# A change to a kernel

A Trainium2 kernel in raw Bass. Each change is traced through the code before it is run; then its result is given, and at the end why.

## The inputs

From the reference program:

~~~python
kernel_name = 'mk_seq_preln_d1_jaxref_r4_5c32e5'
_drawn_inputs = setup_inputs
def setup_inputs(seed: int=0):
    np.random.seed(seed)
    _w = jnp.asarray
    def _L0_attn_setup():
        import jax, jax.numpy as jnp
        import numpy as np
        B, T, D, C = (4, 2048, 256, 64)
        key = jax.random.key(seed)
        k1, k2, k3 = jax.random.split(key, 3)
        out = jax.random.normal(k1, (B, T, D), jnp.float32)
        W_write = jax.random.normal(k2, (D, D), jnp.float32) / np.float32(np.sqrt(D))
        W_read = jax.random.normal(k3, (D, D), jnp.float32) / np.float32(np.sqrt(D))
        decay = jnp.float32(4.6)
        log_alpha = jnp.log(jnp.float32(0.03))
        return {'out': out, 'W_write': W_write, 'W_read': W_read, 'decay': decay, 'log_alpha': log_alpha}
    _L0_attn_in = _L0_attn_setup()
    def _L0_ffn_setup():
        import jax, jax.numpy as jnp
        import numpy as np
        HID = 256
        INTER = 1024
        RDIM = 128
        HEADS = 4
        NUM_EXPERTS = 4096
        NUM_KEYS = 128
        TOPK = 8
        B, T = (2, 512)
        key = jax.random.key(seed)
        ks = jax.random.split(key, 8)
        s = lambda fan_in: 1.0 / np.sqrt(fan_in)
        return {'hidden_states': jax.random.normal(ks[0], (B, T, HID), jnp.float32), 'Wq': jax.random.normal(ks[1], (HEADS * RDIM, HID), jnp.float32) * s(HID), 'keys': jax.random.normal(ks[2], (HEADS, NUM_KEYS, 2, RDIM // 2), jnp.float32) * s(RDIM // 2), 'down_embed': jax.random.normal(ks[3], (NUM_EXPERTS, HID), jnp.float32) * 0.02, 'up_embed': jax.random.normal(ks[4], (NUM_EXPERTS, HID), jnp.float32) * 0.02, 'Wg': jax.random.normal(ks[5], (INTER, HID), jnp.float32) * s(HID), 'Wu': jax.random.normal(ks[6], (INTER, HID), jnp.float32) * s(HID), 'Wd': jax.random.normal(ks[7], (HID, INTER), jnp.float32) * s(INTER)}
    _L0_ffn_in = _L0_ffn_setup()
    _d = {'L0_attn_out': _L0_attn_in['out'], 'L0_attn_W_write': _L0_attn_in['W_write'], 'L0_attn_W_read': _L0_attn_in['W_read'], 'L0_attn_decay': _L0_attn_in['decay'], 'L0_attn_log_alpha': _L0_attn_in['log_alpha'], 'L0_ffn_Wq': _L0_ffn_in['Wq'], 'L0_ffn_keys': _L0_ffn_in['keys'], 'L0_ffn_down_embed': _L0_ffn_in['down_embed'], 'L0_ffn_up_embed': _L0_ffn_in['up_embed'], 'L0_ffn_Wg': _L0_ffn_in['Wg'], 'L0_ffn_Wu': _L0_ffn_in['Wu'], 'L0_ffn_Wd': _L0_ffn_in['Wd']}
    _x0 = _d['L0_attn_out']
    _d['L0_attn_out'] = jax.random.normal(jax.random.fold_in(jax.random.key(seed), 1), (8, 512, 256), dtype=_x0.dtype)
    del _x0
    return _d
def setup_inputs(seed=0):
    import zlib
    import numpy as np
    out = dict(_drawn_inputs(seed))
    spreads = {}
    factors = {'L0_ffn_Wq': 8.0, 'L0_ffn_keys': 8.0, 'L0_ffn_down_embed': 8.0, 'L0_ffn_up_embed': 8.0}
    for name, (base, spread) in spreads.items():
        noise = np.random.default_rng([zlib.crc32(name.encode()), seed]).standard_normal(out[name].shape)
        drawn = base * np.exp(spread * noise) if base else spread * noise
        out[name] = jnp.asarray(drawn.astype(out[name].dtype))
    for name, factor in factors.items():
        out[name] = (out[name] * factor).astype(out[name].dtype)
    return out
~~~

## The kernel

This version passes the check below. Parts that the changes do not touch are left out, as marked.

~~~python
from contextlib import ExitStack
import concourse.bass as bass
from concourse import mybir
ALU = mybir.AluOpType
ACT = mybir.ActivationFunctionType
F32, F16, I32, U32 = mybir.dt.float32, mybir.dt.float16, mybir.dt.int32, mybir.dt.uint32
AX_X = mybir.AxisListType.X
P = 128
NB, T, D = 8, 512, 256
NQ = T // P
KC = D // P
INTER, NIC = 1024, 1024 // P
HEADS, NK, TOPK, HALF = 4, 128, 8, 64
PAIRS = HEADS * TOPK
NE = 4096
# ... lines 16 to 19 left out
X_SCALE = 2.0 ** 10
W_SCALE = 2.0 ** 14
P_SCALE = 2.0 ** 12
RSQRT_SEED = 0x5F3759DF
EXPONENT = 0x7F800000
PIECE = 2048
NPIECE = 2 * KC * NE // PIECE
HALVES = ((0, 0), (0, 1), (1, 0))
def dense_kernel(nc, x, wwrite, wreadT, decay, log_alpha, wq, keys, emb, wg, wu, wd,
                 ident_d, diffs_d, causal_d, iota_d, rank_d, qmask_d, x2_d, tab_d, x1_d, out):
    ctx = ExitStack()
    with ctx:
        ARENA = 36400
        arena = ctx.enter_context(nc.sbuf_tensor("arena", [P, ARENA], F32))
# ... lines 34 to 41 left out
        def sem(name):
            if name not in sems:
                sems[name] = ctx.enter_context(nc.semaphore(name))
            return sems[name]
# ... lines 46 to 59 left out
        raw_gu = e.take(2 * KC * INTER)
        raw_wd = e.take(NIC * D)
        kf32 = e.take(KC * 2 * HEADS * NK)
# ... lines 63 to 68 left out
        max_piece = e.take(PIECE)
        a = Region(arena)
        xin = a.take(NQ * D).rearrange("p (q d) -> p q d", q=NQ)
        xhat = a.take(NQ * D).rearrange("p (q d) -> p q d", q=NQ)
        xT = a.take(KC * (T + 2)).rearrange("p (k t) -> p k t", k=KC)
        v_sb = a.take(NQ * D).rearrange("p (q d) -> p q d", q=NQ)
        split_piece = arena[:, 0:2 * PIECE].rearrange("p (n c) -> p n c", n=2)
# ... lines 76 to 84 left out
        wgu_s = a.take(4 * KC * INTER, F16).rearrange("p (s g k n) -> p s g k n", s=2, g=2, k=KC)
        wd_s = a.take(2 * NIC * D, F16).rearrange("p (s c d) -> p s c d", s=2, c=NIC)
        kf_s = a.take(2 * KC * 2 * HEADS * NK, F16).rearrange("p (s k n) -> p s k n", s=2, k=KC)
        sim = a.take(NQ * 8 * NK).rearrange("p (q g k) -> p q g k", q=NQ, g=8)
        h_s = a.take(2 * NIC * T, F16).rearrange("p (s c t) -> p s c t", s=2, c=NIC)
        gate = a.take(2 * T).rearrange("p (n t) -> p n t", n=2)
        h32 = a.take(2 * T).rearrange("p (n t) -> p n t", n=2)
# ... lines 92 to 118 left out
        x2_sb = c.take(2 * 2 * KC * TH, F16).rearrange("p (n s k t) -> p n s k t", n=2, s=2, k=KC)
# ... lines 120 to 122 left out
        def col(n, k=1):
            return scal[:, n:n + k]
        KF, WG, WU, WD_, DN, UP = range(6)
        mx, mxr, pw, rp, ws = (8 * n for n in range(5))
        SIM_OUT, GATE_IN, H_SCALE, MLP_OUT, Z_IN, PROB, EXP_OUT = range(40, 47)
        DEC, LA, NEG, POS, NAB, EXPN, LNN, LOGG, ALPHA = range(48, 57)
        def embs_part(m):
            down = down_s[:, m].rearrange("p k e -> p (k e)")
            upp = up_s[:, m].rearrange("p i d -> p (i d)")
            half = NPIECE // 2
            def piece(n):
# ... lines 134 to 139 stand in the diff
        x1_q = x1_d.rearrange("b (q t) d -> b t q d", t=P)
        def at(v, b):
            return v[bass.ds(b, 1)]
        block = ctx.enter_context(nc.Block())
        @block.sync
        def _(sp):
            def load_x(b):
                sp.dma_start(xin, at(x_q, b).rearrange("o t q d -> (o t) q d")).then_inc(sem("x_in"), 16)
            load_x(0)
            for dst, src in ((ident[:, :], ident_d), (ww_sb, wwrite.rearrange("(k p) d -> p k d", p=P)),
# ... lines 150 to 152 left out
                sp.dma_start(dst, src).then_inc(sem("const_in"), 16)
            sp.dma_start(wq_sb, wq.rearrange("(g n) d -> n g d", n=HALF)).then_inc(sem("wq_in"), 16)
            sp.dma_start(keys_sb, keys).then_inc(sem("wq_in"), 16)
            sp.dma_start(raw_gu[:, 0:KC * INTER], wg).then_inc(sem("mlp_in"), 16)
            sp.dma_start(raw_gu[:, KC * INTER:2 * KC * INTER], wu).then_inc(sem("mlp_in"), 16)
            sp.dma_start(raw_wd, wd).then_inc(sem("mlp_in"), 16)
            sp.dma_start(max_piece, emb[:, 0:PIECE]).then_inc(sem("piece_in"), 16)
            def prefetch(b):
                sp.wait_ge(sem("xin_used"), b + 1)
                load_x(b + 1)
# ... lines 163 to 171 stand in the diff
                    sp.dma_start(tab_d[bass.ds(b, 1), h].rearrange("o p n t -> (o p) n t"),
# ... lines 173 to 194 stand in the diff
            sp.wait_ge(sem("first_done"), 4)
            def load_tile(b, h):
                src = x2_d[bass.ds(b, 1)].rearrange("o p s k (q t) -> (o p) (s k q) t", q=NQ)[:, :, h * TQ:(h + 1) * TQ]
                sp.dma_start(x2_sb[:, h].rearrange("p s k (q t) -> p (s k q) t", q=NQ), src).then_inc(sem(f"x2_in{h}"), 16)
            def load_tab(b, h):
                sp.dma_start(tab_sb[:, h], tab_d[bass.ds(b, 1), h].rearrange("o p n t -> (o p) n t")).then_inc(sem(f"tab_in{h}"), 16)
            def rows(v, b, h, q):
                return v[bass.ds(b, 1), q * P + h * TQ:q * P + (h + 1) * TQ].rearrange("o t d -> (o t) d")
            def load_res(b, h):
                for q in range(NQ):
                    sp.dma_start(res[(q % 2) * TQ:(q % 2 + 1) * TQ, h, q // 2], rows(x1_d, b, h, q)).then_inc(sem(f"res_in{h}"), 16)
            def store(b, h):
                sp.wait_ge(sem("fin"), 4 * b + 2 * h + 2)
                for q in range(NQ):
                    sp.dma_start(rows(out, b, h, q), fin[(q % 2) * TQ:(q % 2 + 1) * TQ, h, q // 2]).then_inc(sem(f"stored{h}"), 16)
# ... lines 210 to 233 left out
        def _(pe):
# ... lines 235 to 255 left out
            def t1(b):
                transpose_rows(xhat, b, 0, "xhat", "t1_full")
            def values_scores(b):
# ... lines 259 to 273 left out
            def reads(b):
# ... lines 275 to 283 left out
            def t2(b):
                transpose_rows(x2n, b, 5, "x2n", "t2_full")
            def similarities(b):
                pe.wait_ge(sem("x2_lo"), 2 * b + 2)
                for q in range(NQ):
                    for n in range(2):
                        pe.wait_ge(sem(f"sim_free{n}"), (6 - n) * b + q)
                        last = three(bank[2 + n][:, :], lambda s, k: x2s[:, s, k, q * P:(q + 1) * P],
                                     lambda s, k: kf_s[:, s, k, n * 512:(n + 1) * 512])
                        last.then_inc(sem("sim_full"), 1)
            def three(dst, stat, mov, ks=KC):
# ... lines 295 to 300 left out
            def mlp_up(b, c):
                pe.wait_ge(sem(f"mlp_free{c % 2}"), 4 * b + c // 2)
                for g in range(2):
                    last = three(bank[4 + 2 * (c % 2) + g][:, :], lambda s, k: wgu_s[:, s, g, k, c * P:(c + 1) * P],
                                 lambda s, k: x2s[:, s, k])
                last.then_inc(sem("gu_full"), 1)
# ... lines 307 to 313 stand in the diff
                                     lambda s, k: wd_s[:, s, k, :], ks=NIC)
                    last.then_inc(sem("down_full"), 1)
# ... lines 316 to 322 stand in the diff
            pe.wait_ge(sem("wc"), 1)
            t1(0)
# ... lines 325 to 351 stand in the diff
            pe.wait_ge(sem("first_done"), 4)
            def z(b, h, s):
                pe.wait_ge(sem(f"z_free{s % 2}"), 16 * b + 8 * h + s // 2)
# ... lines 355 to 385 left out
            def tile(b, h, rest):
                for s in range(16):
                    n, m = divmod(s + 2, 16)
                    if n <= rest:
                        z(*after(b, h, n), m)
                    if n + 1 <= rest:
                        scatter(*after(b, h, n + 1), m)
                    up(b, h, s)
            for s in range(18):
# ... lines 395 to 401 stand in the diff
            tile(NB - 1, 1, 0)
        @block.scalar
        def _(act):
            def copy(dst, src, scale=1.0):
                return act.activation(dst, src, ACT.Copy, scale=scale)
# ... lines 407 to 413 left out
            copy(wc.rearrange("p k d -> p (k d)"), bank[0][:, :], col(ALPHA)).then_inc(sem("wc"), 1)
            act.wait_ge(sem("scal_chain"), 4)
            act.activation(decay_tab, diffs, ACT.Exp, scale=col(LOGG)).then_inc(sem("act_scal"), 1)
            def xT_out(b):
                for k in range(KC):
                    act.wait_ge(sem("t1_full"), 2 * b + k + 1)
                    copy(xT[:, k, 1:1 + T], bank[k][:, :]).then_inc(sem("xT"), 1)
                    act.wait_ge(sem("xT"), 2 * b + k + 1)
                    act.sem_inc(sem(f"att_free{k}"), 1)
            def v_out(b):
                for n in range(2):
                    act.wait_ge(sem("v_full"), 2 * b + n + 1)
                    copy(v_sb[:, 2 * n:2 * n + 2].rearrange("p q d -> p (q d)"), bank[n][:, :]).then_inc(sem("v"), 1)
                    act.wait_ge(sem("v"), 2 * b + n + 1)
                    act.sem_inc(sem(f"att_free{n}"), 1)
            def x2_hi(b):
                act.wait_ge(sem("x2_out"), 16 * b)
                for k in range(KC):
                    act.wait_ge(sem("t2_full"), 2 * b + k + 1)
                    act.activation(x2s[:, 0, k], bank[k][:, :], ACT.Copy, scale=X_SCALE).then_inc(sem("x2_hi"), 1)
            def sim_out(b, q):
                for n in range(2):
                    act.wait_ge(sem("sim_full"), 8 * b + 2 * q + n + 1)
                    if n == 0 and q == 0:
                        act.wait_ge(sem("topped"), NQ * b)
                    copy(sim[:, q, 4 * n:4 * n + 4].rearrange("p g k -> p (g k)"), bank[2 + n][:, :],
                         col(SIM_OUT)).then_inc(sem("sim"), 1)
                    act.wait_ge(sem("sim"), 8 * b + 2 * q + n + 1)
                    act.sem_inc(sem(f"sim_free{n}"), 1)
            def silu_gate(b, c):
                act.wait_ge(sem("gu_full"), NIC * b + c + 1)
                act.wait_ge(sem(f"mlp_free{c % 2}"), 4 * b + c // 2)
                act.activation(gate[:, c % 2], bank[4 + 2 * (c % 2)][:, :], ACT.Silu, scale=col(GATE_IN)).then_inc(sem("gate"), 1)
            def h_hi(b, c):
                act.wait_ge(sem("h32"), NIC * b + c + 1)
                act.wait_ge(sem("down_full"), 2 * b)
                copy(h_s[:, 0, c], h32[:, c % 2]).then_inc(sem("h_hi"), 1)
            def exp_scores(b):
                act.wait_ge(sem("esub"), b + 1)
                act.activation(esub, esub, ACT.Exp).then_inc(sem("exped"), 1)
            def tab_hi(b):
                act.wait_ge(sem("tab_full"), b + 1)
                act.wait_ge(sem("tab_out"), 32 * b)
                act.activation(tab16[:, 0:2], bank[2][:, 0:2 * P].rearrange("p (n h t) -> p n h t", n=2, h=2),
                               ACT.Copy).then_inc(sem("tab_ij"), 1)
                act.activation(tab16[:, 2], bank[2][:, 2 * P:3 * P].rearrange("p (h t) -> p h t", h=2),
                               ACT.Copy, scale=P_SCALE).then_inc(sem("tab_hi"), 1)
            act.wait_ge(sem("kf_full"), 1)
            for k in range(4):
                copy(kf32[:, k * 512:(k + 1) * 512], bank[4 + k][:, :]).then_inc(sem("kf32"), 1)
            xT_out(0)
# ... lines 465 to 506 stand in the diff
            def silu_of(b, h, s):
                act.wait_ge(sem("z"), 32 * b + 16 * h + s + 1)
                act.wait_ge(sem(f"s_free{s % 2}"), 16 * b + 8 * h + s // 2)
                act.activation(silu_z[:, s % 2], bank[s % 2][:, :], ACT.Silu, scale=col(Z_IN)).then_inc(sem(f"z_free{s % 2}"), 1)
            def g_hi(b, h, s):
# ... lines 512 to 514 left out
                copy(g_s[:, s % 2, 0].rearrange("p i t -> p (i t)"), g32[:, s % 2]).then_inc(sem("g_hi"), 1)
            def p_out(b, h, s):
# ... lines 517 to 519 left out
                act.activation(p_sb[:, h, :, :, 4 * s:4 * s + 4], bank[2 + s % 2][:, :].rearrange("p (t q i) -> p i q t", t=4, q=NQ),
                               ACT.Copy, scale=col(PROB)).then_inc(sem(f"p_free{s % 2}"), 1)
# ... lines 522 to 531 left out
            for s in range(18):
                p_out(*after(0, 0, s // 16), s % 16)
# ... lines 534 to 540 stand in the diff
            tile(NB - 1, 1, 0)
        @block.vector
        def _(dve):
            def chained(name, base=0):
                count = [0]
                def link(ins):
                    count[0] += 1
                    ins.then_inc(sem(name), 1)
                    dve.wait_ge(sem(name), base + count[0])
                return link
            def split(dst, src, scale, hi):
                return dve.scalar_tensor_tensor(dst, src, scale, hi, ALU.mult, ALU.subtract)
            def step_past():
                dve.sem_inc(sem("dve_steps"), 1)
            def rsqrt(link):
                link(dve.tensor_scalar(ve, mv[:, :, 1], EPS, None, ALU.add))
                link(dve.tensor_scalar(nh, ve, -0.5, None, ALU.mult))
                link(dve.tensor_scalar(r0.bitcast(I32), ve.bitcast(I32), 1, None, ALU.arith_shift_right))
                link(dve.tensor_scalar(r1.bitcast(I32), r0.bitcast(I32), -1.0, float(RSQRT_SEED), ALU.mult, ALU.add))
# ... lines 560 to 567 left out
            def normalise(dst, src, link, done):
# ... lines 569 to 576 left out
                for q in range(NQ):
                    last = dve.tensor_scalar(dst[:, q], src[:, q], mv[:, q, 0:1], r[:, q:q + 1], ALU.subtract, ALU.mult)
                last.then_inc(sem(done), 1)
            LN_LINKS = 2 + 4 + 9
            def ln1(b):
                link = chained("ln1_chain", LN_LINKS * b)
                dve.wait_ge(sem("x_in"), 16 * b + 16)
# ... lines 584 to 591 stand in the diff
                    dve.wait_ge(sem("s_full"), NQ * b + s + 1)
# ... lines 593 to 599 stand in the diff
                for n in range(2):
                    dve.wait_ge(sem("r_full"), 2 * b + n + 1)
                    dve.tensor_tensor(x1[:, 2 * n:2 * n + 2].rearrange("p q d -> p (q d)"), bank[n][:, :],
                                      xin[:, 2 * n:2 * n + 2].rearrange("p q d -> p (q d)"), ALU.add).then_inc(sem("x1"), 1)
# ... lines 604 to 609 stand in the diff
            def x2_lo(b):
                for k in range(KC):
                    dve.wait_ge(sem("x2_hi"), 2 * b + k + 1)
                    split(x2s[:, 1, k], bank[k][:, :], X_SCALE, x2s[:, 0, k]).then_inc(sem("x2_lo"), 1)
                    dve.wait_ge(sem("x2_lo"), 2 * b + k + 1)
                    dve.sem_inc(sem(f"att_free{k}"), 1)
            def top8(b, q):
# ... lines 617 to 645 left out
            def ranks(b):
                dve.wait_ge(sem("probs"), b)
                dve.tensor_scalar(rank_of[0], besti, 3, None, ALU.logical_shift_right)
                dve.tensor_scalar(rank_of[1], besti, 7, None, ALU.bitwise_and).then_inc(sem("ranks"), 1)
                dve.wait_ge(sem("ranks"), b + 1)
# ... lines 651 to 658 left out
            def indices(b):
                dve.wait_ge(sem("picks"), b + 1)
                dve.wait_ge(sem("tab_full"), b)
                dve.wait_ge(sem("indices"), b)
                dve.tensor_scalar(past, pick[0], float(NI), float(P - 1), ALU.is_ge, ALU.mult).then_inc(sem("past"), 1)
                dve.tensor_scalar(table[:, 0], pick[0], float(NI - 1), None, ALU.min)
                dve.wait_ge(sem("past"), b + 1)
                dve.tensor_tensor(table[:, 1], pick[1], past, ALU.max).then_inc(sem("indices"), 1)
            def softmax(b):
                link = chained("softmax_chain", 2 * b)
# ... lines 669 to 671 left out
                link(dve.tensor_reduce(esum, e3, AX_X, ALU.add))
                link(dve.reciprocal(esum, esum))
                dve.tensor_tensor(table[:, 2, :].rearrange("p (g k) -> p g k", k=8), e3,
                                  esum.unsqueeze(2).to_broadcast([P, NQ * HEADS, 8]), ALU.mult).then_inc(sem("probs"), 1)
            def hidden(b, c):
                dve.wait_ge(sem("gate"), NIC * b + c + 1)
                dve.wait_ge(sem("h_lo"), NIC * b + max(c - 1, 0))
                dve.scalar_tensor_tensor(h32[:, c % 2], bank[5 + 2 * (c % 2)][:, :], col(H_SCALE), gate[:, c % 2],
# ... lines 680 to 688 stand in the diff
                for q in range(NQ):
                    dve.wait_ge(sem("down_full"), 2 * b + q // 2 + 1)
                    dve.scalar_tensor_tensor(x1m[:, q], bank[2 + q // 2][:, (q % 2) * D:(q % 2 + 1) * D], col(MLP_OUT),
                                             x1k[:, q], ALU.mult, ALU.add).then_inc(sem("x1m"), 1)
                    if q % 2:
                        dve.wait_ge(sem("x1m"), NQ * b + q + 1)
                        dve.sem_inc(sem(f"sim_free{q // 2}"), 1)
            def tab_lo(b):
                dve.wait_ge(sem("tab_hi"), b + 1)
                dve.wait_ge(sem("tab_ij"), b + 1)
                split(tab16[:, 3], bank[2][:, 2 * P:3 * P].rearrange("p (h t) -> p h t", h=2), P_SCALE,
                      tab16[:, 2]).then_inc(sem("tab_lo"), 1)
                dve.wait_ge(sem("tab_lo"), b + 1)
                dve.sem_inc(sem("sim_free0"), 1)
            dve.wait_ge(sem("const_in"), 160)
            dve.tensor_scalar(col(NEG), col(DEC), -1.0, None, ALU.mult).then_inc(sem("scal_chain"), 1)
# ... lines 705 to 708 left out
            ln1(0)
            dve.wait_ge(sem("act_scal"), 2)
            dve.wait_ge(sem("scal_chain"), 3)
            dve.scalar_tensor_tensor(col(LOGG), col(POS), -1.0, col(LNN), ALU.mult, ALU.subtract).then_inc(sem("scal_chain"), 1)
            dve.wait_ge(sem("act_scal"), 4)
            dve.tensor_tensor(decay_tab, decay_tab, causal, ALU.mult).then_inc(sem("decay_tab"), 1)
# ... lines 715 to 717 left out
            for n, v in ((WG, raw_gu[:, 0:KC * INTER]), (WU, raw_gu[:, KC * INTER:]), (WD_, raw_wd)):
                dve.tensor_reduce(col(mx + n), v, AX_X, ALU.max, apply_absolute_value=True).then_inc(sem("w_max"), 1)
            dve.wait_ge(sem("kf32"), 4)
            dve.tensor_reduce(col(mx + KF), kf32, AX_X, ALU.max, apply_absolute_value=True).then_inc(sem("w_max"), 1)
            def scales(first, n, link):
                link(dve.tensor_scalar(col(mxr + first, n), col(mxr + first, n), 1e-30, None, ALU.max))
# ... lines 724 to 731 stand in the diff
            link(dve.tensor_scalar(col(SIM_OUT), col(pw + KF), 1.0 / (X_SCALE * W_SCALE), None, ALU.mult))
            link(dve.tensor_scalar(col(GATE_IN), col(pw + WG), 1.0 / (X_SCALE * W_SCALE), None, ALU.mult))
            link(dve.tensor_scalar(col(H_SCALE), col(rp + WG), 1.0 / (8 * X_SCALE * W_SCALE), None, ALU.mult))
# ... lines 735 to 821 stand in the diff
                dve.wait_ge(sem(f"z_free{s % 2}"), 16 * b + 8 * h + s // 2 + 1)
                if not (isinstance(b, int) and b == h == s == 0):
# ... lines 824 to 827 left out
                dve.tensor_tensor(g32[:, s % 2].rearrange("p (i q t) -> p i q t", i=2, q=NQ),
                                  silu_z[:, s % 2].rearrange("p (i q t) -> p i q t", i=2, q=NQ),
                                  p_sb[:, h, 2 * s:2 * s + 2], ALU.mult).then_inc(sem(f"s_free{s % 2}"), 1)
                if s == 15:
                    dve.wait_ge(sem("s_free1"), 16 * b + 8 * h + 8)
                    dve.wait_ge(sem("s_free0"), 16 * b + 8 * h + 8)
                    dve.sem_inc(sem("p_used"), 1)
            def g_lo(b, h, s):
                dve.wait_ge(sem("g_hi"), 32 * b + 16 * h + s + 1)
                dve.tensor_tensor(g_s[:, s % 2, 1].rearrange("p i t -> p (i t)"), g32[:, s % 2],
                                  g_s[:, s % 2, 0].rearrange("p i t -> p (i t)"), ALU.subtract).then_inc(sem("g_lo"), 1)
            def build_a(b, h, c, step):
# ... lines 840 to 899 left out
            with dve.Fori(1, NB - 1) as b:
# ... lines 901 to 903 left out
            tile(NB - 1, 1, 0)
            finish(NB - 1, 1)
# ... lines 906 to 918 stand in the diff
                G = NQ * HEADS
                n = [0]
                def link(ins):
                    n[0] += 1
                    ins.then_inc(sem("sel_chain"), 1)
                    pool.wait_ge(sem("sel_chain"), SEL * b + n[0])
                for g in range(2):
                    link(pool.tensor_tensor(hit2, hit[g], topf[:, g].unsqueeze(2).to_broadcast([P, G, 8, 8]), ALU.mult))
                    link(pool.tensor_tensor(hit[g][:, :, :, 0:4], hit2[:, :, :, 0:4], hit2[:, :, :, 4:8], ALU.add))
                    link(pool.tensor_tensor(hit2[:, :, :, 0:2], hit[g][:, :, :, 0:2], hit[g][:, :, :, 2:4], ALU.add))
# ... lines 929 to 943 stand in the diff
            pool.wait_ge(sem("first_done"), 4)
            def differ_b(b, h, c):
# ... lines 946 to 949 left out
                pool.tensor_tensor(b_sb[:, c % 2], iota[:, :].unsqueeze(1).to_broadcast([P, 16, P]),
                                   tab_sb[:, h, 1, 16 * c:16 * c + 16].unsqueeze(2).to_broadcast([P, 16, P]),
                                   ALU.subtract).then_inc(sem("b_differ"), 1)
            for n in range(8):
                differ_b(0, n // 4, n % 4)
            with pool.Fori(1, NB) as b:
# ... lines 956 to 1000 left out
~~~

## The check

Each version is built for the chip and then run in the instruction-level simulator with its race detector on. The run must end, and the outputs must be finite and agree with the reference within bounds. A version can fail by a data race, a semaphore race, a deadlock, NaN or inf, wrong values, a read of memory that it has not written, or a refusal by the build. The simulator fills memory that was never written with NaN and refuses most reads of bytes that still belong to an earlier tile.

## Change 1, to the kernel above

~~~diff
--- before.py
+++ after.py
@@ -134,6 +134,9 @@
                 v = down if n < half else upp
                 return v[:, (n % half) * PIECE:(n % half + 1) * PIECE]
             return piece
+        def weight_parts(m):
+            return (kf_s[:, m].rearrange("p k n -> p (k n)"), wgu_s[:, m, 0].rearrange("p k n -> p (k n)"),
+                    wgu_s[:, m, 1].rearrange("p k n -> p (k n)"), wd_s[:, m].rearrange("p c d -> p (c d)"))
         def after(b, h, n):
             return b + (h + n) // 2, (h + n) % 2
         x_q = x.rearrange("b (q t) d -> b t q d", t=P)
@@ -163,9 +166,10 @@
             def store_x2(b):
                 sp.wait_ge(sem("x2_lo"), 2 * b + 2)
                 sp.dma_start(x2_d[bass.ds(b, 1)].rearrange("o p s k t -> (o p) s k t"), x2s).then_inc(sem("x2_out"), 16)
-            def store_ffn(b):
+            def store_rows(b):
                 sp.wait_ge(sem("x1m"), NQ * b + NQ)
                 sp.dma_start(at(x1_q, b).rearrange("o t q d -> (o t) q d"), x1m).then_inc(sem("x1_out"), 16)
+            def store_table(b):
                 sp.wait_ge(sem("tab_ij"), b + 1)
                 sp.wait_ge(sem("tab_lo"), b + 1)
                 for h in range(2):
@@ -173,22 +177,27 @@
                                  tab16[:, :, h]).then_inc(sem("tab_out"), 16)
             prefetch(0)
             store_x2(0)
-            def step(b, more):
+            def step(b, first, more):
                 sp.wait_ge(sem("piece_max"), b + 1)
                 sp.dma_start(max_piece, emb[:, bass.ds(b * PIECE + PIECE, PIECE)]).then_inc(sem("piece_in"), 16)
+                if not first:
+                    store_table(b - 1)
                 if more:
                     prefetch(b + 1)
                 store_x2(b + 1)
-                store_ffn(b)
-            with sp.Fori(0, NB - 2) as b:
-                step(b, True)
-            step(NB - 2, False)
+                store_rows(b)
+            step(0, True, True)
+            with sp.Fori(1, NB - 2) as b:
+                step(b, False, True)
+            step(NB - 2, False, False)
             sp.wait_ge(sem("attn_room_free"), 1)
             for n in range(NPIECE):
                 if n >= 2:
-                    sp.wait_ge(sem("emb_lo"), n - 1)
+                    sp.wait_ge(sem(f"emb_lo{n % 2}"), n // 2)
                 sp.dma_start(split_piece[:, n % 2], emb[:, n * PIECE:(n + 1) * PIECE]).then_inc(sem(f"split_in{n % 2}"), 16)
-            store_ffn(NB - 1)
+            store_table(NB - 2)
+            store_rows(NB - 1)
+            store_table(NB - 1)
             sp.wait_ge(sem("x2_out"), 16 * NB)
             sp.wait_ge(sem("x1_out"), 16 * NB)
             sp.wait_ge(sem("tab_out"), 2 * 16 * NB)
@@ -307,7 +316,7 @@
             def mlp_down(b):
                 pe.wait_ge(sem("h_lo"), NIC * b + NIC)
                 for n in range(2):
-                    pe.wait_ge(sem(f"sim_free{n}"), (6 - n) * b + 4)
+                    pe.wait_ge(sem(f"sim_free{n}"), (6 - n) * b + 5 - n)
                     for q in (2 * n, 2 * n + 1):
                         last = three(bank[2 + n][:, (q % 2) * D:(q % 2 + 1) * D],
                                      lambda s, k: h_s[:, s, k, q * P:(q + 1) * P],
@@ -316,7 +325,7 @@
             def table_t(b):
                 pe.wait_ge(sem("indices"), b + 1)
                 pe.wait_ge(sem("probs"), b + 1)
-                pe.wait_ge(sem("sim_free0"), 6 * b + 5)
+                pe.wait_ge(sem("sim_free0"), 6 * b + 10)
                 for n in range(3):
                     last = pe.transpose(bank[2][:, n * P:(n + 1) * P], table[:, n, :], ident[:, :])
                 last.then_inc(sem("tab_full"), 1)
@@ -325,27 +334,32 @@
             values_scores(0)
             reads(0)
             t2(0)
-            pe.wait_ge(sem("split_w"), 1)
-            with pe.Fori(0, NB - 1) as b:
+            pe.wait_ge(sem("kf_lo"), 1)
+            def sequence(b, first=False, last=False):
                 similarities(b)
-                t1(b + 1)
+                if not last:
+                    t1(b + 1)
+                if first:
+                    pe.wait_ge(sem("mlp_lo"), 3)
                 mlp_up(b, 0)
                 mlp_up(b, 1)
-                values_scores(b + 1)
+                if not first:
+                    table_t(b - 1)
+                if not last:
+                    values_scores(b + 1)
                 mlp_up(b, 2)
-                mlp_up(b, 3)
-                reads(b + 1)
-                for c in range(4, NIC):
+                if not last:
+                    reads(b + 1)
+                for c in range(3, NIC):
                     mlp_up(b, c)
-                t2(b + 1)
+                if not last:
+                    t2(b + 1)
                 mlp_down(b)
-                table_t(b)
-            b = NB - 1
-            similarities(b)
-            for c in range(NIC):
-                mlp_up(b, c)
-            mlp_down(b)
-            table_t(b)
+            sequence(0, first=True)
+            with pe.Fori(1, NB - 1) as b:
+                sequence(b)
+            sequence(NB - 1, last=True)
+            table_t(NB - 1)
             pe.wait_ge(sem("tab_ij"), NB)
             pe.wait_ge(sem("tab_lo"), NB)
             pe.transpose(bank[3][:, 0:P], ident[:, :], ident[:, :]).then_inc(sem("first_done"), 1)
@@ -395,7 +409,9 @@
                 scatter(*after(0, 0, s // 16), s % 16)
             z(0, 0, 0)
             z(0, 0, 1)
-            with pe.Fori(0, NB - 1) as b:
+            tile(0, 0, 2)
+            tile(0, 1, 2)
+            with pe.Fori(1, NB - 1) as b:
                 tile(b, 0, 2)
                 tile(b, 1, 2)
             tile(NB - 1, 0, 1)
@@ -465,42 +481,66 @@
             v_out(0)
             act.wait_ge(sem("w_scales"), 1)
             act.wait_ge(sem("kf32"), 4)
-            copy(wgu_s[:, 0, 0].rearrange("p k n -> p (k n)"), raw_gu[:, 0:KC * INTER], col(ws + WG)).then_inc(sem("w_hi"), 1)
-            copy(wgu_s[:, 0, 1].rearrange("p k n -> p (k n)"), raw_gu[:, KC * INTER:], col(ws + WU)).then_inc(sem("w_hi"), 1)
-            copy(wd_s[:, 0].rearrange("p c d -> p (c d)"), raw_wd, col(ws + WD_)).then_inc(sem("w_hi"), 1)
-            copy(kf_s[:, 0].rearrange("p k n -> p (k n)"), kf32, col(ws + KF)).then_inc(sem("w_hi"), 1)
+            kp, gp, up_, dp = weight_parts(0)
+            copy(kp, kf32, col(ws + KF)).then_inc(sem("w_hi"), 1)
+            copy(gp, raw_gu[:, 0:KC * INTER], col(ws + WG)).then_inc(sem("w_hi"), 1)
+            copy(up_, raw_gu[:, KC * INTER:], col(ws + WU)).then_inc(sem("u_hi"), 1)
+            act.wait_ge(sem("u_hi"), 1)
+            copy(raw_gu[:, KC * INTER:], raw_gu[:, KC * INTER:], col(ws + WU)).then_inc(sem("u_hi"), 1)
             x2_hi(0)
-            with act.Fori(0, NB - 1) as b:
-                for q in range(NQ):
-                    sim_out(b, q)
-                xT_out(b + 1)
+            copy(dp, raw_wd, col(ws + WD_)).then_inc(sem("d_hi"), 1)
+            act.wait_ge(sem("d_hi"), 1)
+            copy(raw_wd, raw_wd, col(ws + WD_)).then_inc(sem("d_hi"), 1)
+            def sequence(b, first=False, last=False):
+                if not first:
+                    exp_scores(b - 1)
+                sim_out(b, 0)
+                sim_out(b, 1)
+                sim_out(b, 2)
+                sim_out(b, 3)
+                if not last:
+                    xT_out(b + 1)
                 silu_gate(b, 0)
                 silu_gate(b, 1)
                 h_hi(b, 0)
-                v_out(b + 1)
-                for c in range(2, NIC):
+                if not first:
+                    tab_hi(b - 1)
+                if not last:
+                    v_out(b + 1)
+                if last:
+                    emb_high(0)
+                silu_gate(b, 2)
+                h_hi(b, 1)
+                for c in range(3, NIC):
+                    if last:
+                        emb_high(c - 2)
                     silu_gate(b, c)
                     h_hi(b, c - 1)
                 h_hi(b, NIC - 1)
-                x2_hi(b + 1)
-                exp_scores(b)
-                tab_hi(b)
+                if not last:
+                    x2_hi(b + 1)
+            emb_hi = embs_part(0)
+            def emb_high(n):
+                scale = col(ws + (DN if n < NPIECE // 2 else UP))
+                if n == 0:
+                    act.wait_ge(sem("e_scales"), 1)
+                act.wait_ge(sem(f"split_in{n % 2}"), 16 * (n // 2 + 1))
+                if n % 2:
+                    copy(split_piece[:, 1], split_piece[:, 1], scale).then_inc(sem("scaled"), 1)
+                    act.wait_ge(sem("scaled"), n // 2 + 1)
+                    scale = 1.0
+                copy(emb_hi(n), split_piece[:, n % 2], scale).then_inc(sem(f"emb_hi{n % 2}"), 1)
+            sequence(0, first=True)
+            with act.Fori(1, NB - 1) as b:
+                sequence(b)
             b = NB - 1
-            for q in range(NQ):
-                sim_out(b, q)
-            silu_gate(b, 0)
-            for c in range(1, NIC):
-                silu_gate(b, c)
-                h_hi(b, c - 1)
-            h_hi(b, NIC - 1)
+            sequence(b, last=True)
             exp_scores(b)
-            emb_hi = embs_part(0)
-            act.wait_ge(sem("e_scales"), 1)
-            for n in range(NPIECE):
-                act.wait_ge(sem(f"split_in{n % 2}"), 16 * (n // 2 + 1))
-                copy(emb_hi(n), split_piece[:, n % 2], col(ws + (DN if n < NPIECE // 2 else UP))).then_inc(sem("emb_hi"), 1)
+            for n in range(NIC - 2, NPIECE):
+                emb_high(n)
             tab_hi(b)
-            act.wait_ge(sem("emb_hi"), NPIECE)
+            act.wait_ge(sem("emb_hi0"), NPIECE // 2)
+            act.wait_ge(sem("emb_hi1"), NPIECE // 2)
             act.wait_ge(sem("tab_hi"), NB)
             act.activation(col(EXPN), col(NAB), ACT.Copy).then_inc(sem("first_done"), 1)
             act.wait_ge(sem("first_done"), 4)
@@ -534,7 +574,9 @@
             silu_of(0, 0, 0)
             silu_of(0, 0, 1)
             g_hi(0, 0, 0)
-            with act.Fori(0, NB - 1) as b:
+            tile(0, 0, 2)
+            tile(0, 1, 2)
+            with act.Fori(1, NB - 1) as b:
                 tile(b, 0, 2)
                 tile(b, 1, 2)
             tile(NB - 1, 0, 1)
@@ -584,8 +626,6 @@
                 dve.wait_ge(sem("t1_full"), 2 * b)
                 dve.wait_ge(sem("x2n"), b)
                 normalise(xhat, xin, link, "xhat")
-                dve.wait_ge(sem("xhat"), b + 1)
-                dve.tensor_tensor(xin, xin, xhat, ALU.add).then_inc(sem("xsum"), 1)
             def masks(b):
                 dve.wait_ge(sem("r_full"), 2 * b)
                 for s in range(NQ):
@@ -593,7 +633,7 @@
                     dve.tensor_tensor(att[s], bank[s % 2][:, 0:T - P * s], decay_tab[:, 0:T - P * s], ALU.mult).then_inc(sem("masked"), 1)
                     dve.wait_ge(sem("masked"), NQ * b + s + 1)
                     dve.sem_inc(sem(f"att_free{s % 2}"), 1)
-            def ln2(b):
+            def add_reads(b):
                 dve.wait_ge(sem("xsum"), b + 1)
                 dve.wait_ge(sem("x2n"), b)
                 dve.wait_ge(sem("x1_kept"), b)
@@ -604,6 +644,7 @@
                     dve.wait_ge(sem("x1"), 2 * b + n + 1)
                     dve.sem_inc(sem(f"att_free{n}"), 1)
                 dve.sem_inc(sem("xin_used"), 1)
+            def ln2(b):
                 link = chained("ln2_chain", LN_LINKS * b)
                 dve.wait_ge(sem("t2_full"), 2 * b)
                 normalise(x2n, x1, link, "x2n")
@@ -680,9 +721,6 @@
                                          ALU.mult, ALU.mult).then_inc(sem("h32"), 1)
                 dve.wait_ge(sem("h32"), NIC * b + c + 1)
                 dve.sem_inc(sem(f"mlp_free{c % 2}"), 1)
-            def h_lo(b, c):
-                dve.wait_ge(sem("h_hi"), NIC * b + c + 1)
-                dve.tensor_tensor(h_s[:, 1, c], h32[:, c % 2], h_s[:, 0, c], ALU.subtract).then_inc(sem("h_lo"), 1)
             def add_mlp(b):
                 dve.wait_ge(sem("x1_out"), 16 * b)
                 dve.wait_ge(sem("x1_kept"), b + 1)
@@ -724,8 +762,6 @@
                 link(dve.tensor_scalar(col(pw + first, n).bitcast(I32), col(mxr + first, n).bitcast(I32), EXPONENT, None, ALU.bitwise_and))
                 link(dve.reciprocal(col(rp + first, n), col(pw + first, n)))
                 link(dve.tensor_scalar(col(ws + first, n), col(rp + first, n), W_SCALE, None, ALU.mult))
-            masks(0)
-            ln2(0)
             link = chained("scale_chain")
             dve.wait_ge(sem("w_maxed"), 1)
             scales(0, 4, link)
@@ -735,87 +771,94 @@
             link(dve.tensor_tensor(col(MLP_OUT), col(pw + WG), col(pw + WU), ALU.mult))
             link(dve.scalar_tensor_tensor(col(MLP_OUT), col(MLP_OUT), 8 / W_SCALE, col(pw + WD_), ALU.mult, ALU.mult))
             dve.sem_inc(sem("w_scales"), 1)
-            dve.wait_ge(sem("w_hi"), 4)
-            link(split(wgu_s[:, 1, 0].rearrange("p k n -> p (k n)"), raw_gu[:, 0:KC * INTER], col(ws + WG),
-                       wgu_s[:, 0, 0].rearrange("p k n -> p (k n)")))
-            link(split(wgu_s[:, 1, 1].rearrange("p k n -> p (k n)"), raw_gu[:, KC * INTER:], col(ws + WU),
-                       wgu_s[:, 0, 1].rearrange("p k n -> p (k n)")))
-            link(split(wd_s[:, 1].rearrange("p c d -> p (c d)"), raw_wd, col(ws + WD_), wd_s[:, 0].rearrange("p c d -> p (c d)")))
-            link(split(kf_s[:, 1].rearrange("p k n -> p (k n)"), kf32, col(ws + KF), kf_s[:, 0].rearrange("p k n -> p (k n)")))
-            dve.sem_inc(sem("split_w"), 1)
+            masks(0)
+            (kh, gh, _, _), (kl, gl, _, _) = weight_parts(0), weight_parts(1)
+            dve.wait_ge(sem("w_hi"), 1)
+            split(kl, kf32, col(ws + KF), kh).then_inc(sem("kf_lo"), 1)
+            add_reads(0)
+            ln2(0)
+            x2_lo(0)
+            dve.wait_ge(sem("w_hi"), 2)
+            split(gl, raw_gu[:, 0:KC * INTER], col(ws + WG), gh).then_inc(sem("mlp_lo"), 1)
             dve.wait_ge(sem("piece_in"), 16)
             dve.tensor_reduce(col(mx + DN), max_piece, AX_X, ALU.max, apply_absolute_value=True).then_inc(sem("piece_max"), 1)
-            dve.wait_ge(sem("piece_max"), 1)
             dve.memset(col(mx + UP), 0.0).then_inc(sem("up_zero"), 1)
             dve.wait_ge(sem("up_zero"), 1)
-            x2_lo(0)
-            with dve.Fori(0, NB - 1) as b:
-                ln1(b + 1)
+            dve.wait_ge(sem("piece_max"), 1)
+            emb_hi, emb_lo = embs_part(0), embs_part(1)
+            def emb_low(n):
+                dve.wait_ge(sem("emb_hi0"), n // 2 + 1)
+                split(emb_lo(n), split_piece[:, 0], col(ws + (DN if n < NPIECE // 2 else UP)), emb_hi(n)).then_inc(sem("emb_lo0"), 1)
+            def sequence(b, first=False, last=False):
+                if first:
+                    dve.sem_inc(sem("sim_free0"), 1)
+                else:
+                    softmax(b - 1)
+                    indices(b - 1)
+                if not last:
+                    ln1(b + 1)
+                else:
+                    link = chained("scale2_chain")
+                    dve.wait_ge(sem("e_maxed"), 1)
+                    scales(DN, 2, link)
+                    link(dve.tensor_scalar(col(Z_IN), col(pw + DN), 1.0 / (X_SCALE * W_SCALE), None, ALU.mult))
+                    link(dve.tensor_scalar(col(PROB), col(rp + DN), 16 / P_SCALE, None, ALU.mult))
+                    link(dve.tensor_scalar(col(EXP_OUT), col(pw + DN), 1.0 / 16, None, ALU.mult))
+                    link(dve.scalar_tensor_tensor(col(EXP_OUT), col(EXP_OUT), 1.0 / W_SCALE, col(pw + UP), ALU.mult, ALU.mult))
+                    dve.sem_inc(sem("e_scales"), 1)
                 top8(b, 0)
                 hidden(b, 0)
                 hidden(b, 1)
-                h_lo(b, 0)
-                masks(b + 1)
+                if not first:
+                    tab_lo(b - 1)
                 top8(b, 1)
+                if not last:
+                    masks(b + 1)
                 hidden(b, 2)
-                h_lo(b, 1)
+                top8(b, 2)
+                if not last:
+                    add_reads(b + 1)
+                else:
+                    top8(b, 3)
+                    ranks(b)
                 hidden(b, 3)
-                h_lo(b, 2)
-                ln2(b + 1)
+                if not last:
+                    ln2(b + 1)
+                else:
+                    emb_low(0)
                 hidden(b, 4)
-                h_lo(b, 3)
-                top8(b, 2)
+                if last:
+                    softmax(b)
+                    indices(b)
                 hidden(b, 5)
-                h_lo(b, 4)
-                top8(b, 3)
-                ranks(b)
+                if last:
+                    emb_low(2)
                 hidden(b, 6)
-                h_lo(b, 5)
                 hidden(b, 7)
-                h_lo(b, 6)
-                h_lo(b, 7)
-                x2_lo(b + 1)
-                dve.wait_ge(sem("piece_in"), 16 * b + 32)
-                dve.tensor_reduce(col(58), max_piece, AX_X, ALU.max, apply_absolute_value=True).then_inc(sem("piece_max"), 1)
-                dve.wait_ge(sem("piece_max"), b + 2)
-                dve.wait_ge(sem("mx_chain"), b)
-                dve.tensor_tensor(col(mx + DN), col(mx + DN), col(58), ALU.max).then_inc(sem("mx_chain"), 1)
-                softmax(b)
-                indices(b)
+                if last:
+                    emb_low(4)
+                else:
+                    x2_lo(b + 1)
+                    top8(b, 3)
+                    ranks(b)
+                    dve.wait_ge(sem("piece_in"), 16 * b + 32)
+                    dve.wait_ge(sem("mx_chain"), b)
+                    dve.tensor_reduce(col(58), max_piece, AX_X, ALU.max, apply_absolute_value=True).then_inc(sem("piece_max"), 1)
+                    dve.wait_ge(sem("piece_max"), b + 2)
+                    dve.tensor_tensor(col(mx + DN), col(mx + DN), col(58), ALU.max).then_inc(sem("mx_chain"), 1)
+                if last:
+                    emb_low(6)
                 add_mlp(b)
-                tab_lo(b)
-            b = NB - 1
+            sequence(0, first=True)
+            with dve.Fori(1, NB - 1) as b:
+                sequence(b)
             dve.wait_ge(sem("t2_full"), 2 * NB)
             dve.wait_ge(sem("mx_chain"), NB - 1)
             dve.sem_inc(sem("e_max"), 1)
             dve.sem_inc(sem("attn_room_free"), 1)
-            for q in range(NQ):
-                top8(b, q)
-                hidden(b, q)
-                if q:
-                    h_lo(b, q - 1)
-            ranks(b)
-            for c in range(4, NIC):
-                hidden(b, c)
-                h_lo(b, c - 1)
-            h_lo(b, NIC - 1)
-            link = chained("scale2_chain")
-            dve.wait_ge(sem("e_maxed"), 1)
-            scales(DN, 2, link)
-            link(dve.tensor_scalar(col(Z_IN), col(pw + DN), 1.0 / (X_SCALE * W_SCALE), None, ALU.mult))
-            link(dve.tensor_scalar(col(PROB), col(rp + DN), 16 / P_SCALE, None, ALU.mult))
-            link(dve.tensor_scalar(col(EXP_OUT), col(pw + DN), 1.0 / 16, None, ALU.mult))
-            link(dve.scalar_tensor_tensor(col(EXP_OUT), col(EXP_OUT), 1.0 / W_SCALE, col(pw + UP), ALU.mult, ALU.mult))
-            dve.sem_inc(sem("e_scales"), 1)
-            softmax(b)
-            indices(b)
-            hi, lo = embs_part(0), embs_part(1)
-            for n in range(NPIECE):
-                dve.wait_ge(sem("emb_hi"), n + 1)
-                split(lo(n), split_piece[:, n % 2], col(ws + (DN if n < NPIECE // 2 else UP)), hi(n)).then_inc(sem("emb_lo"), 1)
-            add_mlp(b)
-            tab_lo(b)
-            dve.wait_ge(sem("emb_lo"), NPIECE)
+            sequence(NB - 1, last=True)
+            tab_lo(NB - 1)
+            dve.wait_ge(sem("emb_lo0"), NPIECE // 2)
             dve.memset(col(59), 0.0).then_inc(sem("first_done"), 1)
             dve.wait_ge(sem("first_done"), 4)
             def product(b, h, s):
@@ -906,13 +949,27 @@
         @block.gpsimd
         def _(pool):
             MAX = bass.bass_isa.ReduceOp.max
+            pool.wait_ge(sem("xhat"), 1)
+            pool.tensor_tensor(xin, xin, xhat, ALU.add).then_inc(sem("xsum"), 1)
             pool.wait_ge(sem("w_max"), 4)
             pool.partition_all_reduce(col(mxr, 4), col(mx, 4), P, MAX).then_inc(sem("w_maxed"), 1)
+            _, _, uh, dh = weight_parts(0)
+            _, _, ul, dl = weight_parts(1)
+            pool.wait_ge(sem("u_hi"), 2)
+            pool.tensor_tensor(ul, raw_gu[:, KC * INTER:], uh, ALU.subtract).then_inc(sem("mlp_lo"), 1)
+            pool.wait_ge(sem("d_hi"), 2)
+            pool.tensor_tensor(dl, raw_wd, dh, ALU.subtract).then_inc(sem("mlp_lo"), 1)
+            def residual(b):
+                pool.wait_ge(sem("xhat"), b + 1)
+                pool.tensor_tensor(xin, xin, xhat, ALU.add).then_inc(sem("xsum"), 1)
             def keep(b):
                 pool.wait_ge(sem("x1"), 2 * b + 2)
                 pool.wait_ge(sem("x1m"), NQ * b)
                 pool.sem_inc(sem("pool_steps"), 1)
                 pool.tensor_copy(x1k, x1).then_inc(sem("x1_kept"), 1)
+            def h_lo(b, c):
+                pool.wait_ge(sem("h_hi"), NIC * b + c + 1)
+                pool.tensor_tensor(h_s[:, 1, c], h32[:, c % 2], h_s[:, 0, c], ALU.subtract).then_inc(sem("h_lo"), 1)
             def select(b):
                 pool.wait_ge(sem("hit"), 3 * b + 3)
                 pool.wait_ge(sem("indices"), b)
@@ -929,15 +986,36 @@
                     link(pool.tensor_tensor(pick[g].rearrange("p (g k) -> p g k", k=8), hit2[:, :, :, 0], hit2[:, :, :, 1], ALU.add))
                 pool.sem_inc(sem("picks"), 1)
             SEL = 8
-            with pool.Fori(0, NB - 1) as b:
+            emb_hi, emb_lo = embs_part(0), embs_part(1)
+            def emb_low(n):
+                pool.wait_ge(sem("emb_hi1"), n // 2 + 1)
+                pool.tensor_tensor(emb_lo(n), split_piece[:, 1], emb_hi(n), ALU.subtract).then_inc(sem("emb_lo1"), 1)
+            def sequence(b, first=False, last=False):
                 keep(b)
-                select(b)
-            keep(NB - 1)
+                if not last:
+                    residual(b + 1)
+                for c in range(3):
+                    h_lo(b, c)
+                if last:
+                    select(b)
+                for c in range(3, NIC):
+                    h_lo(b, c)
+                    if last and c % 2:
+                        emb_low(c - 2)
+                if not last:
+                    select(b)
+                else:
+                    emb_low(7)
+            sequence(0, first=True)
+            with pool.Fori(1, NB - 1) as b:
+                sequence(b)
             pool.wait_ge(sem("e_max"), 1)
             pool.partition_all_reduce(col(mxr + DN, 2), col(mx + DN, 2), P, MAX).then_inc(sem("e_red"), 1)
             pool.wait_ge(sem("e_red"), 1)
             pool.tensor_copy(col(mxr + UP), col(mxr + DN)).then_inc(sem("e_maxed"), 1)
-            select(NB - 1)
+            sequence(NB - 1, last=True)
+            pool.wait_ge(sem("emb_lo1"), NPIECE // 2)
+            pool.wait_ge(sem("h_lo"), NIC * NB)
             pool.wait_ge(sem("picks"), NB)
             pool.wait_ge(sem("x1_kept"), NB)
             pool.memset(col(60), 0.0).then_inc(sem("first_done"), 1)
~~~

### Trace

1. Hunks in order.
 - `weight_parts` names the weight slices.
 - SP: `store_ffn` is split into `store_rows` and `store_table`, with the table one step late. Piece reloads wait on `emb_lo0`/`emb_lo1`.
 - PE: `mlp_down` waits `sim_free0` at 6b+5 and `sim_free1` at 5b+4. `table_t` waits `sim_free0` at 6b+10 and moves into the next sequence. The start gates are `kf_lo` and `mlp_lo`. Loops are peeled.
 - ACT: weight copies are reordered and `raw_gu`/`raw_wd` scaled in place. `exp_scores(b-1)`, `tab_hi(b-1)` and, in the last sequence, `emb_high` are interleaved.
 - DVE: `xsum` and `h_lo` leave, `add_reads` is cut from `ln2`, `sim_free0` gets an extra initial increment, and the order of the sequence is new.
 - Pool: gains `residual`, `h_lo`, two weight lows and the odd `emb_low`.

2. Moved `xsum`. Pool waits `xhat` b+1, then writes `xin`. `add_reads(b)` waits `xsum` b+1 before it reads `xin`, and `xin_used` follows it, so the reload is ordered. `ln1(b+1)` overwrites `xhat` on DVE after `add_reads(b)`, hence after Pool's read. Closed by `dve.wait_ge(sem("xsum"), b + 1)`. Both Pool operands are SBUF fp32, which is legal.

3. Moved `h_lo`. Pool reads `h32[:, c % 2]` and `h_s[:, 0, c]` after `h_hi` 8b+c+1. `hidden(b,c)` waits `h_lo` 8b+max(c-1,0). At c=2 the wait is 8b+1, so slot 0's reader c=0 is finished. At c=0 it is 8b, so all of the previous trip is finished. PE waits 8b+8 before the down product. The old `h_s` is protected because `h_hi` waits `down_full` 2b. No hazard here.

4. Weight lows. ACT issues `uh`, waits, scales `raw_gu`'s second half in place, and raises `u_hi` to 2. Pool waits 2. Could the max reduction still read the raw bytes? `w_scales` follows `w_maxed`, which follows `w_max` 4, and ACT waits `w_scales`. `raw_wd` is ordered the same way. `mlp_lo` is fed by DVE once and Pool twice, and PE waits for the total 3, so it is unambiguous. `kf_lo` has one writer.

5. `sim_free0` in steady state. Each trip adds four from `sim_out`, one from `add_mlp` and one from `tab_lo(b-1)`, so 6. Trip 1 starts at 6. The q waits are 6, 7, 8, 9. `table_t(0)` waits 10, which is all four copies. Only then can `tab_full`, `tab_hi` and `tab_lo(0)` occur and give 11, which `mlp_down(1)` waits for. At b=7: 42..45, then 46, then 47. Increments from ACT and DVE are chained here.

6. `sim_free0` in trip 0. There is no `tab_lo(-1)`, so DVE issues `dve.sem_inc(sem("sim_free0"), 1)` when its `sequence(0)` starts. PE's waits for bank 2 are 0, 1, 2, 3, then 5 in `mlp_down`. The wait for 1 at q=1 is meant to show that ACT has copied q=0 out of `bank[2]`. Is DVE's increment held until after the four copies?
 - Before it DVE waits `w_hi` 2, `piece_in` 16, `up_zero`, `piece_max`. None comes from `sim_out`.
 - ACT's `sim_out(0,0)` waits `sim_full` 1 and `topped` 0. None comes from DVE's increment.
 - PE needs `kf_lo` 1 and `x2_lo` 2. Both precede DVE's increment, so PE may already stand at the wait for 1.
 Therefore either increment can meet value 1. With DVE first, PE overwrites bank 2 for q=1 while ACT may still be reading q=0. With ACT first, DVE's increment can stand in for the q=1 copy at the wait for 2. The wait for 5 in `mlp_down` is a total and is safe, but it comes after all the q waits.

7. Could timing hide it? After `x2_hi(0)` ACT runs two 2048-column copies of `raw_wd` before `sim_out`. After `x2_lo(0)` DVE runs a 2048-column split and a 2048-column reduce. The lengths are similar, and length is no order. Two engines synchronise only through semaphores, and the Trainium skill (the architecture overview) calls unsynced concurrent access a real hazard, on PSUM a hardware error. The ambiguity stands.

8. `sim_free1`: four per trip from ACT and one from `add_mlp`. The waits are 5b+q and 5b+4, with no extra increment. That is consistent.

9. The last sequence, b=7. Even pieces: `emb_high(0)` needs `e_scales`, issued early by DVE after Pool's `e_maxed`. Pool does that reduction before its own `sequence(7)`, and DVE's `e_max` precedes both. `emb_high(2)`, at c=4, needs load 2, hence `emb_lo0` 1, which DVE issues after `hidden(7,3)`. This is reachable. `emb_high(3)`, at c=5, needs Pool's `emb_low(1)` after `h_lo(7,3)`, and ACT issued `h_hi(7,3)` at c=4. Also reachable.

10. `emb_high(4)`, at c=6, needs load 4, hence `emb_lo0` 2, which is DVE's `emb_low(2)`. DVE issues that after `softmax(7)`, `indices(7)` and `hidden(7,5)`. `softmax(7)` consumes the exponentials of `exp_scores(7)`, and ACT issues `exp_scores(b)` only after `sequence(b, last=True)`. The opening lines of `softmax` are left out. If they hold the wait on `exped` 8, which its use of `e3` requires, then DVE waits for ACT's later instruction while ACT waits in `emb_high(4)` for DVE's later one. That closes a cycle. Without such a wait the sum would be an unordered read of `esub`.

11. `store_table`: in step b, `store_table(b-1)` waits `tab_ij` and `tab_lo` at b. `tab_lo(b-1)` belongs to sequence b. `prefetch(b+1)` needs `add_reads(b+1)`, which is later in that same sequence, so SP does not block DVE. The next `piece_max` comes at its end. No cycle here.

12. Weighing. Two faults stand: the ambiguous `sim_free0` wait in trip 0, shown wholly by printed lines, and the probable cycle in trip 7, which rests partly on an unseen wait. The first is met at the second score tile, long before the last sequence, and no ordering between ACT's and DVE's increments exists on any schedule. The forecast is that the detector reports a semaphore race on `sim_free0`. A hang in the last sequence is the alternative if the detector lets that wait pass.

Verdict before the run: it fails with a semaphore race (chance of passing: 4 in 100).

### Result

The version failed with a semaphore race.

~~~text
SemaphoreRace: DVE (I-6523) increments semaphore 148:sim_free0 from 1 to 2 and is not ordered after PE (I-440)'s wait for it >= 1, which can be met by Activation (I-5043) (incremented it to 1) and also by this update: on hardware the wait may pass after either.
~~~

## Trying a fix

Step 6: DVE's start-up `sim_free0` increment (here 1 to 2) is unordered with PE's q=1 wait for 1, met by ACT's. It must follow all four bank-2 copies yet precede `add_mlp(0)`. Step 10's cycle likely follows, so `exp_scores(7)` moves before `emb_high(4)`.

~~~diff
--- before.py
+++ after.py
@@ -514,4 +514,6 @@
                 for c in range(3, NIC):
                     if last:
+                        if c == 5:
+                            exp_scores(b)
                         emb_high(c - 2)
                     silu_gate(b, c)
@@ -536,5 +538,4 @@
             b = NB - 1
             sequence(b, last=True)
-            exp_scores(b)
             for n in range(NIC - 2, NPIECE):
                 emb_high(n)
@@ -791,7 +792,5 @@
                 split(emb_lo(n), split_piece[:, 0], col(ws + (DN if n < NPIECE // 2 else UP)), emb_hi(n)).then_inc(sem("emb_lo0"), 1)
             def sequence(b, first=False, last=False):
-                if first:
-                    dve.sem_inc(sem("sim_free0"), 1)
-                else:
+                if not first:
                     softmax(b - 1)
                     indices(b - 1)
@@ -849,4 +848,7 @@
                 if last:
                     emb_low(6)
+                if first:
+                    dve.wait_ge(sem("sim"), 8)
+                    dve.sem_inc(sem("sim_free0"), 1)
                 add_mlp(b)
             sequence(0, first=True)
~~~

`sim` at 8 follows ACT's fourth `sim_free0` increment and PE's waits for 1 to 3. DVE then gives 5, `mlp_down(0)` proceeds, and `add_mlp(0)` gives 6, so later counts stay. DVE needs nothing from `mlp_down(0)` before that. `exp_scores(7)` follows `h_hi(7,3)`, hence likely the `esub` it waits for, and frees `softmax(7)`. Unprinted waits in `top8`, `ranks` and `softmax` are the remaining risk. Chance of passing: 80 in 100.

The patched version deadlocked.

~~~text
DeadlockException: Deadlock detected!
simulate(): machine quiescent with 11 timeline(s) still parked — deadlock:
  Core 0: ACT waits for PE, PE waits for DVE, DVE waits for ACT.
  The program has branches, so an instruction said to be still to come may never run.
  Core 0: ACT is stuck at I-5413 (EventSemaphore, just before kernel.py:473): tab_full (Sem159) is 7 and must be >= 8. PE I-1415 (Matmult, kernel.py:330) would add 1, but comes 2 instructions after I-1413, where PE is stuck.
  Core 0: PE is stuck at I-1413 (Matmult, kernel.py:330): sim_free0 (Sem148) is 48 and must be >= 52. DVE I-7633 (EventSemaphore, just before kernel.py:864) would add 1, but comes 2 instructions after I-7630, where DVE is stuck.
[cut]
~~~

### A second try, on top of the first

The first fault is gone, and the last sequence now runs through; a wait it hid shows. PE I-1413, in `table_t`, wants `sim_free0` >= 52 and has 48. With b=7 the change's `6 * b + 10` gives 52: 6 for each of eight trips, plus four copies by `sim_out` in a following trip. No trip 8 exists. The remaining DVE increment is `tab_lo(7)`'s, which needs `tab_hi(7)`, where ACT waits for `tab_full` 8, which PE would raise after that wait. All three block. Step 5 counted only transposes inside a trip. The final call must wait for 48, which includes `add_mlp(7)`, the last reader of bank 2; calls inside a trip must keep their four copies. A parameter supplies both counts.

~~~diff
--- before.py
+++ after.py
@@ -323,8 +323,8 @@
                                      lambda s, k: wd_s[:, s, k, :], ks=NIC)
                     last.then_inc(sem("down_full"), 1)
-            def table_t(b):
+            def table_t(b, copied=4):
                 pe.wait_ge(sem("indices"), b + 1)
                 pe.wait_ge(sem("probs"), b + 1)
-                pe.wait_ge(sem("sim_free0"), 6 * b + 10)
+                pe.wait_ge(sem("sim_free0"), 6 * b + 6 + copied)
                 for n in range(3):
                     last = pe.transpose(bank[2][:, n * P:(n + 1) * P], table[:, n, :], ident[:, :])
@@ -360,5 +360,5 @@
                 sequence(b)
             sequence(NB - 1, last=True)
-            table_t(NB - 1)
+            table_t(NB - 1, 0)
             pe.wait_ge(sem("tab_ij"), NB)
             pe.wait_ge(sem("tab_lo"), NB)
~~~

At the end 48 is the exact total: `add_mlp(7)` supplies the last increment, and `tab_lo(7)`'s 49th follows through `tab_full` and `tab_hi`. PE, ACT and DVE can then finish, and SP's `store_table(7)` gets its counts. Waits inside the trips keep their values. The run reached the final table on all three engines, so the remaining risk is in the second phase, whose first tiles the change peeled, and in the value check. Chance of passing: 88 in 100.

The patched version passed the check.

The pass bears out the counts 5, 6 and 48; no chip ran it. It cures both faults, but orders more than needed: `mlp_down(0)` now also waits for DVE's `x2_lo(1)`, `top8(0, 3)` and reduction. The first cause's "must follow all four bank-2 copies" is too strict: following PE's wait for 3 suffices. Moving `exp_scores(7)` guesses at left-out waits; no run tested that hunk alone.

## Why change 1 failed

For a wait for at least a count, on a semaphore whose increments are all 1 as here, an increment that it did not count must be ordered after the wait, or after the increments that it counted. The message applies that rule. The old kernel shows no start-up increment of `sim_free0`: `mlp_down` waited 6b+4, and `add_mlp` and `tab_lo` followed it.

A chip can meet the fault. If DVE counts first, PE may write q=1 into bank 2 while ACT reads q=0. The Trainium skill's PSUM page says such a collision raises an error and returns wrong data. No chip run is shown.

The second run showed another fault, with another rule: a wait can ask only for increments that can come without it. The old `table_t(b)` stood after `mlp_down(b)` in its own trip and waited 6b+5, four copies and `add_mlp(b)`, so its last call was met as well. Moved one trip on, it counts the next trip's copies, which the call after the last trip lacks.

The trace in hindsight. Step 6 decided it: the message names the wait for 1, which the step says either increment can meet. The run took the ACT-first order, while the step's own ACT-first sentence speaks of the wait for 2. Step 12 is false in "Two faults stand": a third was certain, and the second run met it. Step 5 checked `table_t` only inside the trips.

Step 10's cycle rested on the left-out opening of `softmax`, marked as such. The patched version issues `exp_scores(b)` at c == 5, before `emb_high(4)`, so it lacks the cycle. The first run stopped too early to meet it, and the second already had the move, so no run settles whether it was real.

To carry over. When a peeled first trip replaces a missing increment with a bare one, check that, for every smaller wait on that semaphore, it is ordered after the wait or after the increments that the wait counts. Then recount the wait of each call moved to another trip or past the loop, the last one included, against the increments that can come without it.
